# A change to a kernel

A Trainium2 kernel in raw Bass. Each change is traced through the code before it is run; then its result is given, and at the end why.

## The inputs

The reference program's inputs, by name, type and shape:

~~~text
L0_attn_x: float32 [4, 512, 512]
L0_attn_Wq: float32 [512, 16, 32]
L0_attn_bq: float32 [16, 32]
L0_attn_Wk: float32 [512, 16, 1]
L0_attn_bk: float32 [16, 1]
L0_attn_Wv: float32 [512, 16, 1]
L0_attn_bv: float32 [16, 1]
L0_ffn_weight: float32 [512, 512]
L0_ffn_bias: float32 [512]
L0_ffn_centroids: float32 [64, 512]
L0_ffn_assignments: int32 [512]
L0_c: float32 [4, 512]
L0_wmod: float32 [512, 3072]
L1_attn_w_q: float32 [512, 4096]
L1_attn_w_k: float32 [512, 1024]
L1_attn_w_v: float32 [512, 1024]
L1_attn_w_o: float32 [4096, 512]
L1_ffn_gate_wq: int32 [1792, 512]
L1_ffn_gate_scale: float32 [1792]
L1_ffn_up_wq: int32 [1792, 512]
L1_ffn_up_scale: float32 [1792]
L1_ffn_down_wq: int32 [512, 1792]
L1_ffn_down_scale: float32 [512]
L1_c: float32 [4, 512]
L1_wmod: float32 [512, 3072]
~~~

## The kernel

This version passes the check below. Parts that the changes do not touch are left out, as marked.

~~~python
from contextlib import ExitStack
import concourse.bass as bass
from concourse import mybir
ALU = mybir.AluOpType
ACT = mybir.ActivationFunctionType
AX = mybir.AxisListType
F32 = mybir.dt.float32
F32R = mybir.dt.float32r
BF16 = mybir.dt.bfloat16
I32 = mybir.dt.int32
P = 128
EPS = 1e-5
# ... lines 13 to 16 left out
MOD_SA, MOD_CA, MOD_GA, MOD_SB, MOD_CB, MOD_GB = range(6)
def adaln_two_blocks(nc, x, Wq, bq, Wk, bk, Wv, bv, ffn_w, ffn_b, cent, assign, c0, wmod0,
                     w_q, w_k, w_v, w_o, gate_wq, gate_s, up_wq, up_s, down_wq, down_s, c1, wmod1, out):
    B, S, D = x.shape
    DC = D // P
    TB = S // P
    NT = B * TB
# ... lines 24 to 26 left out
    HD = P
# ... lines 28 to 33 left out
    PAIR = 2
    assert D == 512 and S == 512 and E0 * H0 == D and GQ * HD == D and F % P == 0
    x_t = x.rearrange("b (t p) d -> b p t d", p=P)
    out_t = out.rearrange("b (t p) d -> b p t d", p=P)
    mid = nc.dram_tensor("x_mid", [B, S, D], F32, kind="Internal").ap()
    mid_t = mid.rearrange("b (t p) d -> b p t d", p=P)
    att = nc.dram_tensor("attended", [B, S, D], F32, kind="Internal").ap()
    att_t = att.rearrange("b (t p) d -> b p t d", p=P)
    ctx = ExitStack()
    with ctx:
# ... lines 44 to 47 left out
        def sem(name):
            names[0] += 1
            return ctx.enter_context(nc.semaphore(f"{name}_{names[0]}"))
# ... lines 51 to 56 left out
        rstd_2 = sb(ctx, "rstd_2", [P, NT], F32)
# ... lines 58 to 62 left out
        def mods_finish(link, layer, turned_mods, first, end, tmp):
            m = mod[layer]
            span = slice(DC * first, DC * end)
            link(nc.vector.tensor_copy(m[:, span, :], turned_mods.rearrange("p (n b) -> p n b", b=B)[:, span, :]))
            for which in range(first, end):
                v = m[:, DC * which:DC * which + DC, :]
                if which in (MOD_CA, MOD_CB):
                    link(nc.vector.tensor_scalar(v, v, 1.0, None, ALU.add))
                if which in (MOD_GA, MOD_GB):
                    link(nc.vector.tensor_scalar(tmp[:, 0], v, 0.0, 2.0, ALU.is_ge, ALU.mult))
                    link(nc.vector.tensor_scalar(tmp[:, 0], tmp[:, 0], 1.0, None, ALU.subtract))
# ... lines 74 to 83 left out
        def normalise(link, xt, mv, std, xh):
            link(nc.vector.reciprocal(std[:], std[:]))
            for t in range(TB):
                last = nc.vector.tensor_scalar(xh[:, t, :], xt[:, t, :], mv[:, t, 0:1], std[:, t:t + 1],
                                               ALU.subtract, ALU.mult)
# ... lines 89 to 93 left out
        def modulate(dst, bank, layer, scale, shift, c, b):
            return nc.scalar.activation(dst, ps[:, bank, :], ACT.Identity,
                                        bias=mod[layer][:, DC * shift + c, b:b + 1],
                                        scale=mod[layer][:, DC * scale + c, b:b + 1])
# ... lines 98 to 107 left out
        hA = [sb(second, f"hA{i}", [P, DC, PAIR * S], F32R) for i in range(2)]
# ... lines 109 to 131 left out
        with l0:
# ... lines 133 to 138 left out
            MODS = [(layer, v) for layer in range(2) for v in range(6)]
            MODS_EARLY = 8
            ld_wm = [sem(f"ld_wm{k}") for k in range(len(MODS) // 2)]
# ... lines 142 to 145 left out
            def make_mod(pe, m, banks, wm):
# ... lines 147 to 149 left out
                for k in range(DC):
                    last = nc.tensor.matmul(ps[0:B, banks + m % 2, :], cT[:, MODS[m][0], k, :], wm[:, k, :],
                                            start=(k == 0), stop=(k == DC - 1))
                last.then_inc(rows_full, 1)
            def copy_mod(act, m, banks):
                act.wait_ge(rows_full, m + 1)
                if m >= 2:
                    act.wait_ge(mods_ps, m - 1)
                nc.scalar.activation(mrow[:, m % 2, :], ps[0:B, banks + m % 2, :], ACT.Copy).then_inc(rows_copied, 1)
            def turn_mod(pe, m, turned):
                pe.wait_ge(rows_copied, m + 1)
                for c in range(DC):
                    k = (MODS[m][1] * DC + c) * B
# ... lines 163 to 165 left out
            with a:
# ... lines 167 to 177 left out
                hT = sb(a, "hT", [P, DC, S], F32)
# ... lines 179 to 187 left out
                var_done, std_done, xh_done, turned, hT_done = (sem(n) for n in ("var", "std", "xh", "turned", "hT"))
# ... lines 189 to 198 left out
                BANK_R, BANK_T, BANK_P, BANK_G = 0, 2, 6, 7
# ... lines 200 to 203 left out
                with nc.Block() as block:
                    @block.sync
                    def _(sp):
# ... lines 207 to 209 left out
                        def load_wm(dst, src, k, done):
                            cols = slice(2 * D * k, 2 * D * (k + 1))
                            sp.dma_start(dst, src.rearrange("(c p) n -> p c n", p=P)[:, :, cols]).then_inc(done, 16)
# ... lines 213 to 253 left out
                    def _(act):
# ... lines 255 to 261 left out
                        def transposed(b):
# ... lines 263 to 266 left out
                            for c in range(DC):
                                act.wait_ge(turned, DC * b + c + 1)
                                modulate(hT[:, c, :], BANK_T + c, 0, MOD_CA, MOD_SA, c, b).then_inc(hT_done, 1)
                        def copy_rows(m):
                            copy_mod(act, m, BANK_R)
# ... lines 272 to 291 left out
                    def _(dve):
                        n_chain = [0]
                        def link(ins):
                            n_chain[0] += 1
                            ins.then_inc(chain, 1)
                            dve.wait_ge(chain, n_chain[0])
# ... lines 298 to 320 left out
                        mods_finish(link, 0, turned_mods[0], MOD_SA, MOD_GA, tmp_g)
                        dve.sem_inc(mods_done, 1)
                        for b in range(B):
# ... lines 324 to 336 left out
                            nc.vector.tensor_tensor(s3, s3, wide(red[:, 0]), ALU.subtract).then_inc(logits, 1)
# ... lines 338 to 363 left out
                        dve.wait_ge(mods_ps, MODS_EARLY)
                        mods_finish(link, 0, turned_mods[0], MOD_SB, 6, tmp_g)
                        mods_finish(link, 1, turned_mods[1], MOD_SA, MOD_GA, tmp_g)
                    @block.tensor
                    def _(pe):
# ... lines 369 to 376 left out
                        def turn(b):
                            pe.wait_ge(xh_done, b + 1)
                            for c in range(DC):
                                if b >= 1:
                                    pe.wait_ge(hT_done, DC * (b - 1) + c + 1)
                                turn_chunk(BANK_T + c, xh, c).then_inc(turned, 1)
                        def make_rows(m):
                            layer, which = MODS[m]
                            wm = wm0[:, :, which * D:(which + 1) * D] if layer == 0 else wm1_b[:, :, which * D:(which + 1) * D]
                            make_mod(pe, m, BANK_R, wm)
                        def turn_rows(m):
                            turn_mod(pe, m, turned_mods[MODS[m][0]])
# ... lines 389 to 396 left out
                        for b in range(B):
                            if b == 0:
                                turn_rows(2)
                            pe.wait_ge(hT_done, DC * (b + 1))
                            if b >= 1:
                                pe.wait_ge(logits, b)
                            for t in range(TB):
                                for c in range(DC):
                                    last = nc.tensor.matmul(ps[:, BANK_P, t * 3 * E0:(t + 1) * 3 * E0],
                                                            hT[:, c, t * P:(t + 1) * P], wcat[:, c, :],
                                                            start=(c == 0), stop=(c == DC - 1))
                            last.then_inc(projected, 1)
                            if b + 1 < B:
                                turn(b + 1)
                            if b >= 1:
                                pe.wait_ge(gates_copied, b)
                            else:
                                make_rows(3)
                                pe.wait_ge(mods_done, 2)
                            gate_rows(pe, BANK_G, 0, MOD_GA, b).then_inc(gates_ps, 1)
                            for m in MODS_BEHIND[b]:
                                if m > 3:
                                    make_rows(m)
                            for m in MODS_BEHIND[b]:
                                turn_rows(m)
            f = ExitStack()
            with f:
                wT = [sb(f, f"wT{i}", [P, DC, D], F32R) for i in range(2)]
                cenT = sb(f, "cenT", [P, DC, NCL], F32)
                stats = sb(f, "stats", [P, NT, 6], F32)
                mv = sb(f, "mv", [P, TB, 2], F32)
                shift = sb(f, "shift", [P, NT], F32)
                std = sb(f, "std", [P, TB], F32)
                xh = sb(f, "xh", [P, TB, D], F32)
                hT = sb(f, "hT", [P, DC, S], F32)
                hP = [sb(f, f"hP{i}", [P, 2, DC, S], F32R) for i in range(2)]
                dense = sb(f, "dense", [P, NT, D], F32)
                wf = dense[:, NT - DC:, :]
                lg = sb(f, "lg", [P, TB, NCL], F32)
                pr = sb(f, "pr", [P, TB, NCL], F32)
                top = sb(f, "top", [P, TB, NCL], F32)
                red = sb(f, "red", [P, 3, TB], F32)
                qsel = sb(f, "qsel", [P, NT], F32)
                topc = sb(f, "topc", [P, NCL], F32)
                topv = sb(f, "topv", [NCL, 2], F32)
                ones = sb(f, "ones", [NCL, P], F32)
                selb = sb(f, "selb", [NCL, P], F32)
                clid = sb(f, "clid", [NCL, 1], I32)
                clidf = sb(f, "clidf", [NCL, 1], F32)
                onehot = asg[:].bitcast(F32)
                ROW_LO = 32
                with ExitStack() as early:
                    bias_hi = sb(early, "bias_hi", [ROW_LO + 1, D], F32R)
                rsel = sb(f, "rsel", [P, D], F32)
                bias_p = sb(f, "bias_p", [ROW_LO + 1, D], F32R)
                ones_p = sb(f, "ones_p", [ROW_LO + 1, P], F32R)
                gsel = sb(f, "gsel", [P, B, D], F32)
                names_ = ("chain", "var", "std", "xh", "turned", "hT", "hi", "lo", "cen_ps", "cenT", "w_ps", "wf", "w_hi",
                          "w_lo", "lgps", "lg", "ex", "iota", "zeroed", "bias_hi", "bias", "top_done", "top_ps", "selb", "rsel_ps",
                          "rsel", "gate_ps", "gsel", "dense", "drained", "u_done", "x2", "stored",
                          "var_2", "std_2", "rstd_2", "xh_2", "turned_2", "hf_2", "hi_2", "lo_2")
# ... lines 458 to 463 stand in the diff
                        for t in range(NT):
                            sp.wait_ge(s["x2"], t + 1)
                            sp.dma_start(mid_t[t // TB][:, t % TB, :], X[:, t, :]).then_inc(s["stored"], 16)
                        sp.wait_ge(s["stored"], 16 * NT)
                    @block.gpsimd
                    def _(pool):
                        nc.gpsimd.iota(clid[:], pattern=[[0, 1]], base=0, channel_multiplier=1).then_inc(s["iota"], 1)
                        nc.gpsimd.memset(bias_p[:].bitcast(F32), 0.0).then_inc(s["zeroed"], 1)
                        nc.gpsimd.memset(ones_p[:].bitcast(F32), 1.0).then_inc(s["zeroed"], 1)
                        nc.gpsimd.memset(ones[:], 1.0).then_inc(s["zeroed"], 1)
                        nc.gpsimd.memset(top[:], 0.0).then_inc(s["zeroed"], 1)
                        for c in range(DC):
                            pool.wait_ge(s["wf"], c + 1)
                            pool.wait_ge(s["w_hi"], c + 1)
                            nc.gpsimd.tensor_tensor(wT[1][:, c, :], wf[:, c, :], wT[0][:, c, :].bitcast(F32),
                                                    ALU.subtract).then_inc(s["w_lo"], 1)
# ... lines 480 to 485 stand in the diff
                            act.wait_ge(s["var"], b + 1)
                            nc.scalar.activation(std[:], mv[:, :, 1], ACT.Sqrt).then_inc(s["std"], 1)
                        def transposed(b):
                            if b >= 1:
                                act.wait_ge(s["lgps"], b)
                                act.wait_ge(s["lo"], DC * b)
                            if b >= 2:
                                act.wait_ge(s["dense"], TB * (b - 1))
                            for c in range(DC):
                                act.wait_ge(s["turned"], DC * b + c + 1)
                                modulate(hT[:, c, :], BANK_T + c, 0, MOD_CB, MOD_SB, c, b).then_inc(s["hT"], 1)
                                modulate(hP[0][:, b % 2, c, :], BANK_T + c, 0, MOD_CB, MOD_SB, c, b).then_inc(s["hi"], 1)
                        def drain(t):
                            act.wait_ge(s["dense"], t + 1)
                            if t >= NT - DC:
                                act.wait_ge(s["w_lo"], DC)
                            nc.scalar.activation(dense[:, t, :], ps[:, BANK_D + t % 2, :], ACT.Copy).then_inc(s["drained"], 1)
                        act.wait_ge(s["cen_ps"], 1)
                        nc.scalar.activation(cenT[:], ps[:, BANK_X, 0:DC * NCL].rearrange("p (c k) -> p c k", c=DC),
                                             ACT.Copy).then_inc(s["cenT"], 1)
                        for c in range(DC):
                            act.wait_ge(s["w_ps"], c + 1)
                            nc.scalar.activation(wf[:, c, :], ps[:, BANK_T + c, :], ACT.Copy).then_inc(s["wf"], 1)
                            nc.scalar.activation(wT[0][:, c, :], ps[:, BANK_T + c, :], ACT.Copy).then_inc(s["w_hi"], 1)
                            if c == 1:
                                root(0)
                        nc.scalar.activation(bias_hi[:], bias_r[0:ROW_LO + 1, :], ACT.Copy).then_inc(s["bias_hi"], 1)
                        act.wait_ge(s["zeroed"], 1)
                        nc.scalar.activation(bias_p[0:1, :], bias_r[0:1, :], ACT.Copy).then_inc(s["bias"], 1)
                        transposed(0)
                        for b in range(B):
                            if b + 1 < B:
                                root(b + 1)
                            act.wait_ge(s["lg"], b + 1)
                            nc.scalar.activation(lg[:], lg[:], ACT.Exp, scale=1.0 / TEMPERATURE).then_inc(s["ex"], 1)
                            for t in range(TB):
                                drain(TB * b + t)
                                if t == 1 and b + 1 < B:
                                    transposed(b + 1)
                        act.wait_ge(s["rsel_ps"], 1)
                        nc.scalar.activation(rsel[:], ps[:, BANK_L, :], ACT.Copy).then_inc(s["rsel"], 1)
                        copy_mod(act, MODS_EARLY, BANK_D)
                        copy_mod(act, MODS_EARLY + 1, BANK_D)
                        for i in range(PAIR):
                            tiles = slice(TB * i, TB * (i + 1))
                            act.wait_ge(s["var_2"], i + 1)
                            nc.scalar.activation(rstd_2[:, tiles], mv_2[:, tiles, 1], ACT.Sqrt).then_inc(s["std_2"], 1)
                            act.wait_ge(s["rstd_2"], i + 1)
                            for t in range(TB * i, TB * (i + 1)):
                                last = nc.scalar.activation(xh[:, t % TB, :], X[:, t, :], ACT.Identity, bias=shift[:, t:t + 1],
                                                            scale=rstd_2[:, t:t + 1])
                            last.then_inc(s["xh_2"], 1)
                            if i == 0:
                                for m in range(MODS_EARLY + 2, len(MODS)):
                                    copy_mod(act, m, BANK_D)
                            for c in range(DC):
                                act.wait_ge(s["turned_2"], DC * i + c + 1)
                                if i == 1:
                                    act.wait_ge(s["lo_2"], c + 1)
                                modulate(hT[:, c, :], BANK_T + c, 1, MOD_CA, MOD_SA, c, i).then_inc(s["hf_2"], 1)
                                modulate(hA[0][:, c, i * S:(i + 1) * S], BANK_T + c, 1, MOD_CA, MOD_SA, c, i).then_inc(s["hi_2"], 1)
                    @block.vector
                    def _(dve):
                        n_chain = [0]
                        def link(ins):
                            n_chain[0] += 1
                            ins.then_inc(s["chain"], 1)
                            dve.wait_ge(s["chain"], n_chain[0])
                        def statistics(b):
                            tile_stats(link, X[:, b * TB:(b + 1) * TB, :], stats, mv).then_inc(s["var"], 1)
                        def normal(b):
                            dve.wait_ge(s["std"], b + 1)
                            if b >= 1:
                                dve.wait_ge(s["turned"], DC * b)
                            normalise(link, X[:, b * TB:(b + 1) * TB, :], mv, std, xh).then_inc(s["xh"], 1)
                        statistics(0)
                        normal(0)
                        dve.wait_ge(s["iota"], 1)
                        link(nc.vector.tensor_copy(clidf[:], clid[:]))
                        link(nc.vector.tensor_scalar(onehot, asg[:], clidf[:, 0:1], None, ALU.is_equal))
                        dve.wait_ge(s["zeroed"], 4)
                        dve.wait_ge(s["bias_hi"], 1)
                        nc.vector.tensor_tensor(bias_p[ROW_LO:ROW_LO + 1, :], bias_r[ROW_LO:ROW_LO + 1, :],
                                                bias_hi[ROW_LO:ROW_LO + 1, :].bitcast(F32), ALU.subtract).then_inc(s["bias"], 1)
                        wide = lambda v: v.rearrange("p (k o) -> p k o", o=1).to_broadcast([P, TB, NCL])
                        for b in range(B):
                            for c in range(DC):
                                dve.wait_ge(s["hi"], DC * b + c + 1)
                                nc.vector.tensor_tensor(hP[1][:, b % 2, c, :], hT[:, c, :], hP[0][:, b % 2, c, :].bitcast(F32),
                                                        ALU.subtract).then_inc(s["lo"], 1)
                            if b + 1 < B:
                                dve.wait_ge(s["xh"], b + 1)
                                statistics(b + 1)
                            dve.wait_ge(s["lgps"], b + 1)
                            lp = ps[:, BANK_L, 0:TB * NCL].rearrange("p (t k) -> p t k", t=TB)
                            link(nc.vector.tensor_reduce(red[:, 0], lp, AX.X, ALU.max))
                            nc.vector.tensor_tensor(lg[:], lp, wide(red[:, 0]), ALU.subtract).then_inc(s["lg"], 1)
                            if b + 1 < B:
                                normal(b + 1)
                            dve.wait_ge(s["ex"], b + 1)
                            link(nc.vector.tensor_reduce(red[:, 1], lg[:], AX.X, ALU.add))
                            link(nc.vector.reciprocal(red[:, 1], red[:, 1]))
                            link(nc.vector.tensor_tensor(pr[:], lg[:], wide(red[:, 1]), ALU.mult))
                            link(nc.vector.tensor_reduce(red[:, 2], pr[:], AX.X, ALU.max))
                            link(nc.vector.tensor_scalar(qsel[:, b * TB:(b + 1) * TB], red[:, 2], THRESHOLD, None, ALU.is_gt))
                            link(nc.vector.tensor_tensor(top[:], top[:], pr[:], ALU.max))
                        nc.vector.tensor_reduce(topc[:], top[:].rearrange("p t k -> p k t"), AX.X, ALU.max).then_inc(s["top_done"], 1)
                        dve.wait_ge(s["top_ps"], 1)
                        link(nc.vector.tensor_reduce(topv[:, 0:1], ps[0:NCL, BANK_X, 0:P], AX.X, ALU.max))
                        link(nc.vector.tensor_scalar(topv[:, 1:2], topv[:, 0:1], THRESHOLD, None, ALU.is_gt))
                        nc.vector.tensor_scalar(selb[:], ones[:], topv[:, 1:2], None, ALU.mult).then_inc(s["selb"], 1)
                        dve.wait_ge(s["rsel"], 1)
                        dve.wait_ge(s["gate_ps"], B)
                        for b in range(B):
                            last = nc.vector.tensor_tensor(gsel[:, b, :], ps[:, BANK_T + b, :], rsel[:], ALU.mult)
                            last.then_inc(s["gsel"], 1)
                        def gated(b):
                            if b == 0:
                                dve.wait_ge(s["gsel"], B)
                            for t in range(TB * b, TB * (b + 1)):
                                dve.wait_ge(s["drained"], t + 1)
                                nc.vector.scalar_tensor_tensor(dense[:, t, :], dense[:, t, :], qsel[:, t:t + 1],
                                                               gsel[:, b, :], ALU.mult, ALU.mult).then_inc(s["u_done"], 1)
                        def statistics_2(b):
                            for t in range(TB * b, TB * (b + 1)):
                                dve.wait_ge(s["x2"], t + 1)
                                last = nc.vector.bn_stats(stats[:, t, :], X[:, t, :])
                            return last
                        def variances_2(first, end):
                            for t in range(first, end):
                                last = nc.vector.bn_aggr(mv_2[:, t, :], stats[:, t, :])
                            link(last)
                            nc.vector.tensor_scalar(mv_2[:, first:end, 1], mv_2[:, first:end, 1], EPS, None, ALU.add) \
                                .then_inc(s["var_2"], 1)
                        def inverse_2(i):
                            tiles = slice(TB * i, TB * (i + 1))
                            dve.wait_ge(s["std_2"], i + 1)
# ... lines 623 to 634 stand in the diff
                        variances_2(0, TB)
                        gated(2)
                        inverse_2(0)
# ... lines 638 to 649 stand in the diff
                        for c in range(DC):
                            last = nc.tensor.transpose(ps[:, BANK_X, c * NCL:(c + 1) * NCL], cen_in[:, c * P:(c + 1) * P],
                                                       ident[0:NCL, 0:NCL])
                        last.then_inc(s["cen_ps"], 1)
                        for c in range(DC):
                            for o in range(DC):
                                last = nc.tensor.transpose(ps[:, BANK_T + c, o * P:(o + 1) * P],
                                                           w_in[:, o, c * P:(c + 1) * P], ident[:])
                            last.then_inc(s["w_ps"], 1)
                        def turn(b):
                            pe.wait_ge(s["xh"], b + 1)
                            for c in range(DC):
                                if b == 0:
                                    pe.wait_ge(s["w_hi"], c + 1)
                                else:
                                    pe.wait_ge(s["hi"], DC * (b - 1) + c + 1)
                                turn_chunk(BANK_T + c, xh, c).then_inc(s["turned"], 1)
                        def linear(t):
                            b, r = t // TB, t % TB
                            if t >= 2:
                                pe.wait_ge(s["drained"], t - 1)
                            if t == 0:
                                pe.wait_ge(s["w_lo"], DC)
                                pe.wait_ge(s["bias"], 2)
                            if r == 0:
                                pe.wait_ge(s["lo"], DC * (b + 1))
                            bank = ps[:, BANK_D + t % 2, :]
                            nc.tensor.matmul(bank, ones_p[:], bias_p[:], start=True, stop=False)
                            for c in range(DC):
                                for n, (i, k) in enumerate(((0, 0), (1, 0), (0, 1))):
                                    last = nc.tensor.matmul(bank, hP[i][:, b % 2, c, r * P:(r + 1) * P], wT[k][:, c, :],
                                                            start=False, stop=(c == DC - 1 and n == 2))
                            last.then_inc(s["dense"], 1)
                        turn(0)
                        for b in range(B):
                            if b == 0:
                                pe.wait_ge(s["cenT"], 1)
                            else:
                                pe.wait_ge(s["lg"], b)
                            pe.wait_ge(s["hT"], DC * (b + 1))
                            for t in range(TB):
                                for c in range(DC):
                                    last = nc.tensor.matmul(ps[:, BANK_L, t * NCL:(t + 1) * NCL],
                                                            hT[:, c, t * P:(t + 1) * P], cenT[:, c, :],
                                                            start=(c == 0), stop=(c == DC - 1))
                            last.then_inc(s["lgps"], 1)
                            linear(TB * b)
                            linear(TB * b + 1)
                            if b + 1 < B:
                                turn(b + 1)
                            else:
                                pe.wait_ge(s["hi"], DC * B)
                                for i in range(B):
                                    last = gate_rows(pe, BANK_T + i, 0, MOD_GB, i).then_inc(s["gate_ps"], 1)
                                pe.wait_ge(s["top_done"], 1)
                                nc.tensor.transpose(ps[0:NCL, BANK_X, 0:P], topc[:], ident[:]).then_inc(s["top_ps"], 1)
                            linear(TB * b + 2)
                            if b == B - 1:
                                pe.wait_ge(s["selb"], 1)
                                nc.tensor.matmul(ps[:, BANK_L, :], selb[:], onehot, start=True, stop=True).then_inc(s["rsel_ps"], 1)
                            linear(TB * b + 3)
                        pe.wait_ge(s["drained"], NT)
                        for m in range(MODS_EARLY, len(MODS)):
                            at_ = (m - MODS_EARLY) * D
                            make_mod(pe, m, BANK_D, wm1_a[:, :, at_:at_ + D])
                            if m > MODS_EARLY:
                                turn_mod(pe, m - 1, turned_late)
                        turn_mod(pe, len(MODS) - 1, turned_late)
                        pe.wait_ge(s["gsel"], B)
                        for i in range(PAIR):
                            pe.wait_ge(s["xh_2"], i + 1)
                            for c in range(DC):
                                if i >= 1:
                                    pe.wait_ge(s["hi_2"], c + 1)
                                turn_chunk(BANK_T + c, xh, c).then_inc(s["turned_2"], 1)
        a = ExitStack()
        with a:
            NP = PAIR * TB
            UNITS = PAIR * GQ
            KEYS = [(i + 1) * P for i in range(TB)]
            SC = [(3, 0, 0), (2, 1, 0), (1, 2, 0), (0, 2, 256)]
            PO = {3: 0, 2: 512, 1: 896, 0: 1152}
            PW = 1280
            T0, T2, T1 = 0, 512, 768
            TW = 1152
            PVS = [(T0, 512, 0, 0), (T1, 384, P, 1), (T2, 256, 2 * P, 2)]
            BANK_S, BANK_T, BANK_V, BANK_J = 0, 3, 5, 6
            JOBS = ["V0", "K0", "Q0", "K1", "Q1", "V1"] + [f"Q{u}" for u in range(2, UNITS)] + \
                   [f"W{t}" for t in range(NP)]
            NJ = len(JOBS)
            TJOBS = ["V0"] + [f"0.{k}" for k in range(3)] + ["V1"] + [f"{u}.{k}" for u in range(1, UNITS) for k in range(3)]
            NTJ = len(TJOBS)
            TJOB = {n: i for i, n in enumerate(TJOBS)}
            assert NJ % 2 == 0 and NTJ % 2 == 0
            JOB = {n: i for i, n in enumerate(JOBS)}
            wq_in = sb(a, "wq_in", [P, DC, D], F32)
            wo_in = sb(a, "wo_in", [P, GQ, D], F32)
            wq = [sb(a, f"wq{i}", [P, DC, D], F32R) for i in range(2)]
            wk = [sb(a, f"wk{i}", [P, DC, HD], F32R) for i in range(2)]
            wv = [sb(a, f"wv{i}", [P, DC, HD], F32R) for i in range(2)]
            wo = [sb(a, f"wo{i}", [P, GQ, D], F32R) for i in range(2)]
            hT = hA
            acc = sb(a, "acc", [P, NP, D], F32)
            wq_v = w_q.rearrange("(c p) n -> p c n", p=P)
            wo_v = w_o.rearrange("(g h p) n -> g p h n", p=P, h=GQ)
            wo_ld = sem("wo_ld")
            qkv_split, wo_split = sem("qkv_split"), sem("wo_split")
            NSPL = 2 + GQ
            def load_q(sp, g):
                sp.dma_start(wq_in[:], wq_v[:, :, bass.ts(g, D)]).then_inc(q_in, 16)
            waits_seen = sem("waits_seen")
            def round_part(dst, src):
                nc.gpsimd.sem_inc(waits_seen, 1)
                return nc.gpsimd.tensor_copy(dst, src)
            def split_qkv(pool, hi_done, hi_base, before):
                n = 0
                for dst, src, w in ((wv, wv_in, HD), (wk, wk_in, HD), (wq, wq_in, D)):
                    for q in range(w // HD):
                        cols = slice(q * HD, (q + 1) * HD)
                        before(n)
                        round_part(dst[0][:, :, cols], src[:, :, cols]).then_inc(hi_done, 1)
                        n += 1
                        pool.wait_ge(hi_done, hi_base + n)
                        nc.gpsimd.tensor_tensor(dst[1][:, :, cols], src[:, :, cols], dst[0][:, :, cols].bitcast(F32),
                                                ALU.subtract).then_inc(qkv_split, 1)
            at = ExitStack()
            with at:
                with ExitStack() as early:
                    rows_1 = sb(early, "rows_1", [P, TB, D], F32)
                    hf = sb(early, "hf", [P, PAIR, DC, S], F32)
                kT = [sb(at, f"kT{i}", [P, PAIR, S], F32R) for i in range(2)]
                oT = [sb(at, f"oT{i}", [P, PAIR, GQ, S], F32R) for i in range(2)]
                vT = sb(at, "vT", [P, S], F32)
                V = [sb(at, f"V{i}", [P, PAIR, TB - 1, HD], F32R) for i in range(2)]
                qT = [sb(at, f"qT{i}", [P, 2, S - P], F32R) for i in range(2)]
# ... lines 785 to 811 left out
                BANK_G = (0, 1, 2, 5)
# ... lines 813 to 833 left out
                with nc.Block() as block:
# ... lines 835 to 849 left out
                    def _(pool):
# ... lines 851 to 864 left out
                        for pair in range(B // PAIR):
                            with pool.Fori(NKV * pair, NKV * (pair + 1)) as g:
                                pool.wait_ge(wo_ld, 16 * g + 16)
                                pool.wait_ge(job_full, NJ * g + 1)
                                for h in range(GQ):
                                    round_part(wo[0][:, h, :], wo_in[:, h, :]).then_inc(w_hi, 1)
                                    pool.wait_ge(w_hi, HIS * g + (NSPL + h + 1))
                                    nc.gpsimd.tensor_tensor(wo[1][:, h, :], wo_in[:, h, :], wo[0][:, h, :].bitcast(F32),
                                                            ALU.subtract).then_inc(wo_split, 1)
# ... lines 874 to 887 left out
                    def _(pe):
# ... lines 889 to 892 left out
                        for pair in range(B // PAIR):
# ... lines 894 to 909 left out
                            with pe.Fori(NKV * pair, NKV * (pair + 1)) as g:
# ... lines 911 to 914 left out
                                def project(name, w, cols, b):
                                    bank = job_bank(name)
                                    for c in range(DC):
                                        for n, (i, k) in enumerate(((0, 0), (0, 1), (1, 0))):
                                            last = nc.tensor.matmul(ps[:, bank, :], w[i][:, c, cols],
                                                                    hT[k][:, c, b * S:(b + 1) * S],
# ... lines 921 to 923 left out
                                def q_project(u):
                                    h = u % GQ
                                    project(f"Q{u}", wq, slice(h * HD, (h + 1) * HD), u // GQ)
                                def turn_bank(name):
                                    j = TJOB[name]
                                    pe.wait_ge(t_ready, NTJ * g + (j + 1))
                                    return BANK_T + j % 2
# ... lines 931 to 989 left out
                                project("V0", wv, slice(0, HD), 0)
                                split_done(2)
                                project("K0", wk, slice(0, HD), 0)
# ... lines 993 to 997 left out
                                project("K1", wk, slice(0, HD), 1)
# ... lines 999 to 1003 left out
                                project("V1", wv, slice(0, HD), 1)
# ... lines 1005 to 1024 left out
                    def _(act):
# ... lines 1026 to 1029 left out
                        tiles = slice(TB * PAIR, NT)
                        nc.scalar.activation(rstd_2[:, tiles], mv_2[:, tiles, 1], ACT.Sqrt).then_inc(std_late, 1)
# ... lines 1032 to 1034 left out
                        for pair in range(B // PAIR):
# ... lines 1036 to 1038 left out
                            for i in range(PAIR if pair >= 1 else 0):
                                for c in range(DC):
                                    act.wait_ge(n_turned, DC * (PAIR * (pair - 1) + i) + c + 1)
                                    modulate(hf[:, i, c, :], BANK_H[i][c], 1, MOD_CA, MOD_SA, c, PAIR * pair + i).then_inc(n_hf, 1)
                            with act.Fori(NKV * pair, NKV * (pair + 1)) as g:
                                def hi(name, dst, first, scale=1.0):
# ... lines 1045 to 1048 left out
                                    nc.scalar.activation(dst, bank[:, S - dst.shape[-1]:], ACT.Copy, scale=scale).then_inc(job_hi, 1)
# ... lines 1050 to 1061 left out
                                def turned_hi(name, dst, col, single=None, single_col=0):
                                    act.wait_ge(t_full, turned(g, name))
                                    bank = ps[:, BANK_T + TJOB[name] % 2, :]
# ... lines 1065 to 1106 left out
                        nc.scalar.activation(rstd_2[:, 0:1], rstd_2[:, 0:1], ACT.Sqrt)
# ... lines 1108 to 1110 left out
                    def _(dve):
# ... lines 1112 to 1115 left out
                        def link(ins):
                            n_chain[0] += 1
                            ins.then_inc(late_chain, 1)
                            dve.wait_ge(late_chain, n_chain[0])
# ... lines 1120 to 1122 left out
                        link(nc.vector.reciprocal(rstd_2[:, TB * PAIR:], rstd_2[:, TB * PAIR:]))
                        dve.wait_ge(masked, 2)
                        for pair in range(B // PAIR):
                            for i in range(PAIR if pair >= 1 else 0):
                                dve.wait_ge(ld_x[i], 16 * pair)
                                for t in range(TB):
                                    n = (PAIR * pair + i) * TB + t
                                    last = nc.vector.tensor_scalar(rows(i, t), rows(i, t), mv_2[:, n, 0:1], rstd_2[:, n:n + 1],
                                                                   ALU.subtract, ALU.mult)
                                last.then_inc(n_xh, 1)
                            for i in range(PAIR if pair >= 1 else 0):
                                for c in range(DC + 1):
                                    n = DC * (PAIR * (pair - 1) + i) + c
                                    if c < DC:
                                        dve.wait_ge(n_hf, n + 1)
                                        nc.vector.tensor_copy(hT[0][:, c, i * S:(i + 1) * S], hf[:, i, c, :]).then_inc(n_hi, 1)
                                    if c >= 1:
                                        dve.wait_ge(n_hi, n)
                                        nc.vector.tensor_tensor(hT[1][:, c - 1, i * S:(i + 1) * S], hf[:, i, c - 1, :],
                                                                hT[0][:, c - 1, i * S:(i + 1) * S].bitcast(F32),
                                                                ALU.subtract).then_inc(n_lo, 1)
                            with dve.Fori(NKV * pair, NKV * (pair + 1)) as g:
                                def lo(name, dst, hi_part, done, scale=1.0):
                                    j = JOB[name]
                                    dve.wait_ge(job_hi, NKQ * g + (KQ_JOBS.index(name) + 1))
                                    nc.vector.scalar_tensor_tensor(dst, ps[:, BANK_J + j % 2, S - dst.shape[-1]:], scale, hi_part.bitcast(F32),
                                                                   ALU.mult, ALU.subtract).then_inc(done, 1)
# ... lines 1150 to 1169 left out
                                def turned_lo(name, dst, hi_part, col):
                                    dve.wait_ge(t_hi, turned(g, name))
                                    nc.vector.tensor_tensor(dst, ps[:, BANK_T + TJOB[name] % 2, col:col + dst.shape[-1]],
                                                            hi_part.bitcast(F32), ALU.subtract).then_inc(t_ready, 1)
# ... lines 1174 to 1191 left out
                                for u in range(UNITS):
# ... lines 1193 to 1206 left out
                                    nc.vector.tensor_tensor(oT[1][:, u // GQ, u % GQ, :], ps[:, BANK_V, :],
                                                            oT[0][:, u // GQ, u % GQ, :].bitcast(F32), ALU.subtract) \
# ... lines 1209 to 1215 left out
        with f:
# ... lines 1217 to 1221 left out
            hd = [sb(f, f"hd{i}", [P, FC, S], F32R) for i in (1, 0)][::-1]
# ... lines 1223 to 1233 left out
            hT = [sb(f, f"hT{i}", [P, DC, S], F32R) for i in range(2)]
            sg = sb(f, "sg", [P, 2, S], F32)
            hid = sb(f, "hid", [P, 2, S], F32)
# ... lines 1237 to 1243 left out
            BANK_T, BANK_W = 4, 5
# ... lines 1245 to 1247 left out
            with nc.Block() as block:
# ... lines 1249 to 1287 left out
                def _(pool):
# ... lines 1289 to 1295 left out
                    add_attention(0, slice(1, 2))
# ... lines 1297 to 1299 left out
                def _(act):
# ... lines 1301 to 1306 left out
                    def modulated(r, b):
                        for c in range(DC):
# ... lines 1309 to 1312 left out
                            for dst, done in ((hf[:, c % 2, :], "hf"), (hT[0][:, c, :], "hi")):
                                nc.scalar.activation(dst, ps[:, BANK_T + c, :], ACT.Identity, bias=bias, scale=scale) \
                                    .then_inc(s[done], 1)
# ... lines 1316 to 1340 left out
                def _(dve):
# ... lines 1342 to 1352 left out
                    def normal(r, tiles, dst):
# ... lines 1354 to 1356 left out
                        for t in range(TB):
                            nc.vector.tensor_scalar(dst[:, t, :], tiles(t), mv[:, t, 0:1], std[:, t:t + 1],
                                                    ALU.subtract, ALU.mult).then_inc(s["xh"], 1)
                    def lows(r):
                        for c in range(DC):
                            dve.wait_ge(s["hi"], DC * r + (DC + c + 1))
                            nc.vector.tensor_tensor(hT[1][:, c, :], hf[:, c % 2, :], hT[0][:, c, :].bitcast(F32),
                                                    ALU.subtract).then_inc(s["lo"], 1)
# ... lines 1365 to 1373 left out
                    def batch(n, first, here, other):
                        for j in range(FC):
# ... lines 1376 to 1385 left out
                            nc.vector.tensor_tensor(hd[1][:, j, :], hid[:, j % 2, :], hd[0][:, j, :].bitcast(F32),
                                                    ALU.subtract).then_inc(s["hlo"], 1)
# ... lines 1388 to 1431 left out
                def _(pe):
                    def turn(r, src):
                        pe.wait_ge(s["xh"], TB * r + TB)
                        for c in range(DC):
                            pe.wait_ge(s["hi"], DC * r + (c + 1))
                            turn_chunk(BANK_T + c, src, c).then_inc(s["turned"], 1)
# ... lines 1438 to 1454 left out
                    def batch(n, first):
                        for j in range(FC):
# ... lines 1457 to 1465 left out
                            for w, bank, done in ((gw, 2 * (j % 2), "gate"), (uw, 2 * (j % 2) + 1, "up")):
                                for c in range(DC):
                                    for h in range(2):
                                        last = nc.tensor.matmul(ps[:, bank, :], w[:, c, j * P:(j + 1) * P], hT[h][:, c, :],
                                                                start=(c == 0 and h == 0), stop=(c == DC - 1 and h == 1))
                                last.then_inc(s[done], 1)
# ... lines 1472 to 1512 left out
~~~

## The check

Each version is built for the chip and then run in the instruction-level simulator with its race detector on. The run must end, and the outputs must be finite and agree with the reference within bounds. A version can fail by a data race, a semaphore race, a deadlock, NaN or inf, wrong values, a read of memory that it has not written, or a refusal by the build. The simulator fills memory that was never written with NaN and refuses most reads of bytes that still belong to an earlier tile.

## Change 1, to the kernel above

~~~diff
--- before.py
+++ after.py
@@ -458,6 +458,11 @@
                 s = {n: sem("f_" + n) for n in names_}
                 BANK_L, BANK_X = 0, 1
                 BANK_T, BANK_D = 2, 6
+                def lows_2(engine, ops, i):
+                    for c in range(DC):
+                        engine.wait_ge(s["hi_2"], DC * i + c + 1)
+                        ops.tensor_tensor(hA[1][:, c, i * S:(i + 1) * S], hT[:, c, :],
+                                          hA[0][:, c, i * S:(i + 1) * S].bitcast(F32), ALU.subtract).then_inc(s["lo_2"], 1)
                 with nc.Block() as block:
                     @block.sync
                     def _(sp):
@@ -480,6 +485,7 @@
                         for t in range(NT):
                             pool.wait_ge(s["u_done"], t + 1)
                             nc.gpsimd.tensor_tensor(X[:, t, :], X[:, t, :], dense[:, t, :], ALU.add).then_inc(s["x2"], 1)
+                        lows_2(pool, nc.gpsimd, 0)
                     @block.scalar
                     def _(act):
                         def root(b):
@@ -623,12 +629,6 @@
                             link(nc.vector.reciprocal(rstd_2[:, tiles], rstd_2[:, tiles]))
                             nc.vector.scalar_tensor_tensor(shift[:, tiles], mv_2[:, tiles, 0], -1.0, rstd_2[:, tiles],
                                                            ALU.mult, ALU.mult).then_inc(s["rstd_2"], 1)
-                        def lows_2(i):
-                            for c in range(DC):
-                                dve.wait_ge(s["hi_2"], DC * i + c + 1)
-                                nc.vector.tensor_tensor(hA[1][:, c, i * S:(i + 1) * S], hT[:, c, :],
-                                                        hA[0][:, c, i * S:(i + 1) * S].bitcast(F32), ALU.subtract) \
-                                    .then_inc(s["lo_2"], 1)
                         gated(0)
                         gated(1)
                         link(statistics_2(0))
@@ -638,12 +638,11 @@
                         link(statistics_2(1))
                         variances_2(TB, 2 * TB)
                         gated(3)
-                        lows_2(0)
                         inverse_2(1)
                         for b in range(PAIR, B):
                             last = statistics_2(b)
                         link(last)
-                        lows_2(1)
+                        lows_2(dve, nc.vector, 1)
                         variances_2(TB * PAIR, NT)
                     @block.tensor
                     def _(pe):
~~~

### Trace

1. The diff, hunk by hunk.
 - Hunk 1 adds `lows_2(engine, ops, i)` before the block. It waits on `hi_2`, reads `hT[:, c, :]` and the i-half of `hA[0]`, writes the i-half of `hA[1]` and increments `lo_2`.
 - Hunk 2 puts `lows_2(pool, nc.gpsimd, 0)` at the end of the GpSimd stream, after the NT additions into `X`.
 - Hunk 3 removes the old VectorE-only `lows_2(i)`.
 - Hunk 4 removes `lows_2(0)` between `gated(3)` and `inverse_2(1)`, and rewrites `lows_2(1)` as `lows_2(dve, nc.vector, 1)`.
 - Shapes, slices and semaphore names stay as they were. No buffer, PSUM bank or tile is added.

2. Sizes. D = 512 and P = 128 give DC = 4, and S = 512 gives TB = 4. The calls `gated(0)` to `gated(3)` imply B = 4, so NT = 16. PAIR = 2. The new helper makes four instructions per call, each [128, 512].

3. Are the operands legal on GpSimd? All three lie in SBUF: `hT` is F32, `hA[0]` is bitcast to F32 and `hA[1]` is F32R. The same stream already issues a `tensor_tensor` subtract into the F32R `wT[1]` with F32 inputs. There is no PSUM operand, so the Trainium skill's rule that GpSimd cannot reach PSUM is kept. Each core works on its own 16 partitions and the three operands share partitions, so no cross-core read arises among them.

4. Who writes the bytes read? For i = 0, c = 0 ScalarE issues `modulate(hT[:, c, :], ...)` with `hf_2`, then `modulate(hA[0][:, c, ...])` with `hi_2`. The pool waits for `hi_2` >= 1. ScalarE is a strict FIFO per the skill, and the second activation carries the increment, so both sources are covered just as they were for VectorE. For c = 3 the pool waits for 4. There is no uninitialised read here.

5. Can the moved call deadlock? The pool reaches it after its 16th `u_done`, which `gated(3)` supplies. In the printed order `gated(3)` now precedes `inverse_2(1)`, and nothing before it waits on `lo_2`. `inverse_2(1)` waits for `std_2` >= 2. ScalarE gives that after its i = 0 modulations and after `var_2` >= 2, which `variances_2(TB, 2 * TB)` supplies before `gated(3)`. `statistics_2(2)` and `statistics_2(3)` need `x2` up to 16, all of which the pool produces before its own `hi_2` waits. ScalarE's i = 0 turn needs `turned_2`, not `lo_2`. No cycle appears.

6. Does the removal of `lows_2(0)` from VectorE drop a wait that others leaned on? It held VectorE until `hi_2` reached 4 before `inverse_2(1)`. `inverse_2(1)` waits on `std_2` >= 2, whose activation stands behind all i = 0 modulations in the ScalarE queue. The writes to `rstd_2` and `shift` cover tiles 4 to 7, which ScalarE reads only after `rstd_2` >= 2. This closes.

7. Now the count on `lo_2`. The only printed waiter in this block is ScalarE at i = 1: `act.wait_ge(s["lo_2"], c + 1)`, followed by `modulate(hT[:, c, :], ...)`. The wait guards the overwrite of `hT[:, c, :]` against the i = 0 read of the same chunk. Before the change VectorE gave all eight increments in program order, so a count of c + 1 meant that i = 0 chunk c had been read. Now GpSimd gives four (i = 0) and VectorE four (i = 1). Can a VectorE increment land before the pool's four are complete?

8. First trip, c = 0: ScalarE waits for `lo_2` >= 1. VectorE's first increment needs `hi_2` >= 4·1 + 0 + 1 = 5, and ScalarE gives the fifth `hi_2` only after this wait. So only the pool's chunk 0 can meet it. `hT[:, 0, :]` is safe.

9. Second trip, c = 1: ScalarE has raised `hi_2` to 5. VectorE, past its statistics, sees `hi_2` >= 5, performs chunk 0 of i = 1 and raises `lo_2`. The pool may be anywhere in its chunk 1. So `lo_2` >= 2 can be met by pool chunk 0 plus pool chunk 1, or by pool chunk 0 plus VectorE chunk 0. In the second case ScalarE writes `hT[:, 1, :]` while the pool still reads it.

10. Does some other wait force the pool ahead? VectorE's `lows_2(1)` follows `statistics_2(3)`, which needs `x2` >= 16. That orders the pool's additions, not its `lo_2` instructions. PE's i = 1 turn waits for `hi_2` >= c + 1, from ScalarE, and `xh_2`; neither comes from the pool's subtractions. ScalarE's `turned_2` waits come from PE. Nothing orders VectorE's increment after pool chunk 1.

11. Last trip, c = 3: the wait is `lo_2` >= 4. The pool's chunk 0 and VectorE's chunks 0, 1 and 2 (needing `hi_2` 5, 6, 7) sum to 4, so the pool's chunks 1, 2 and 3 could all still be pending. The ambiguity grows with c.

12. How likely is the wrong order in time? The skill puts a two-input fp32 subtraction on GpSimd at about 2.6 cycles per element, near 1.1 µs for 512, and VectorE at about half of that. ScalarE needs two activations per chunk before each VectorE step. The pool may usually stay ahead, so the values may come out right in a run. The order is nevertheless not established by any semaphore.

13. Is mixing engines on one semaphore harmless elsewhere? `bias` takes one increment each from ScalarE and VectorE, and its waiter asks for the total of 2, so either order means the same. `lo_2` differs: its waiter asks for partial counts that different producers can satisfy.

14. Remaining places. `hA[1]` halves written by the pool and VectorE are disjoint (columns 0–511 and 512–1023). No printed instruction of this block reads `hA[1]`. VectorE's i = 1 read of `hT[:, c, :]` follows ScalarE's write through `hi_2`.

15. Weighing. The structure ends, the operands are legal and every source is written before it is read. The one fault is `act.wait_ge(s["lo_2"], c + 1)` for c >= 1, which unordered increments of GpSimd and VectorE can both meet. An unordered `hT` overwrite follows from it as a data race. The ambiguous wait is met first, and it exists on every schedule. The forecast is a semaphore race, with a data race on `hT[:, 1, :]` as the second possibility.

Verdict before the run: it fails with a semaphore race (chance of passing: 7 in 100).

### Result

The version failed with a semaphore race.

~~~text
SemaphoreRace: DVE (I-1282) increments semaphore 187:f_lo_2_158 from 4 to 5 and is not ordered after Activation (I-982)'s wait for it >= 2, which can be met by Pool (I-804) (incremented it to 2) and also by this update: on hardware the wait may pass after either.
~~~

## Trying a fix

Step 9 found it: Activation (I-982)'s `lo_2` wait for 2 is met by Pool (I-804), while DVE (I-1282) raises 4 to 5 unordered. The `lows_2(dve, ...)` call must stop feeding that wait; VectorE's existing semaphore `lo` needs no added semaphore.

~~~diff
--- before.py
+++ after.py
@@ -463,5 +463,5 @@
                         engine.wait_ge(s["hi_2"], DC * i + c + 1)
                         ops.tensor_tensor(hA[1][:, c, i * S:(i + 1) * S], hT[:, c, :],
-                                          hA[0][:, c, i * S:(i + 1) * S].bitcast(F32), ALU.subtract).then_inc(s["lo_2"], 1)
+                                          hA[0][:, c, i * S:(i + 1) * S].bitcast(F32), ALU.subtract).then_inc(s["lo_2" if i == 0 else "lo"], 1)
                 with nc.Block() as block:
                     @block.sync
~~~

Only GpSimd now raises `lo_2`, from 0 to 4, so each ScalarE wait names one chunk already read from `hT`. VectorE raises `lo` from 16 to 20, in order after the increments that every printed `lo` wait counts. The remaining risks are a left-out wait for eight `lo_2` increments or a second fault hidden by the first. Both look small, since the printed block counts only four. Chance of passing: 91 in 100.

The patched version passed the check.

The run confirms the cure in the check: `lo_2` now counts GpSimd's four reads alone, from 0 to 4 (the patched version was not run on a chip). It adds no wait. The move to GpSimd stays. `lo` now counts two kinds of VectorE work, harmless because the four new increments follow the first sixteen in VectorE's own order and the printed `lo` waits stop at 16. No other printed place shows the slip, and no left-out wait for eight made the run fail.

## Why change 1 failed

The rule behind the message is that a wait for a count must not be open to an update ordered neither after the wait nor after the increments it counted. In the passing kernel VectorE issued all eight `lo_2` increments in program order, so the first four were always the i = 0 reads. On a chip, a Pool lagging in chunk 1 could read overwritten `hT`, making the low part in `hA[1]` wrong (not run).

The trace in hindsight. Steps 7 to 9 decided it, and the wait for 2 that step 9 singles out is the one reported. The checker found VectorE's update not ordered after that wait; that nothing orders it after Pool's chunk 1, as step 10 says, is read from the code. Step 12's guess on timing agrees with the count of 4 before the update, since all four Pool increments had landed by then. The data race on `hT[:, 1, :]` named in step 15 was not reported; the patched version lacks it, because each overwrite waits for Pool's own `lo_2` count. Step 2 inferred B from the `gated` calls.

To carry over. When part of a loop moves to another engine but keeps its semaphore, check every wait for a partial count: if increments of both engines can make up that count with no order between them, the count no longer says which work is done.
